# A change to a kernel

A Trainium2 kernel in raw Bass. Each change is traced through the code before it is run; then its result is given, and at the end why.

## The inputs

From the reference program:

~~~python
kernel_name = 'mk_metaformer_d1_conv_nchw512_r2_c18b30'
~~~

The reference program's inputs, by name, type and shape:

~~~text
x: float32 [8, 256, 32, 32]
L0_conv_qkv_w: float32 [768, 256, 1, 1]
L0_conv_agg_dw_w: float32 [768, 1, 5, 5]
L0_conv_agg_pw_w: float32 [768, 8, 1, 1]
L0_conv_proj_w: float32 [256, 512, 1, 1]
L0_conv_bn_gamma: float32 [256]
L0_conv_bn_beta: float32 [256]
L0_conv_bn_mean: float32 [256]
L0_conv_bn_var: float32 [256]
L0_ffn_router_w: float32 [11, 256]
L0_ffn_W1: float32 [6, 256, 341]
L0_ffn_b1: float32 [6, 341]
L0_ffn_W2: float32 [6, 341, 256]
L0_ffn_b2: float32 [6, 256]
~~~

## The kernel

This version passes the check below. Parts that the changes do not touch are left out, as marked.

~~~python
import numpy as np
from contextlib import ExitStack
import concourse.bass as bass
from concourse import mybir
F32 = mybir.dt.float32
F16 = mybir.dt.float16
U32 = mybir.dt.uint32
ALU = mybir.AluOpType
ACT = mybir.ActivationFunctionType
AX_X = mybir.AxisListType.X
P = 128
B, C, HH, WW = 8, 256, 32, 32
T = HH * WW
CT = C // P
QKV = 3 * C
QT = QKV // P
DIM = 8
TAPS = 5
E, F = 6, 341
FT = (E * F + P - 1) // P
NP_ = 11
CH = 512
NCH = T // CH
TT = T // P
HG = P // DIM
RD = P + HG
WB = 2
GB = 4
LAG = 3
X_SCALE, W_SCALE, G_SCALE = 256.0, 64.0, 16.0
LN_C_EPS, LN_T_EPS, ATT_EPS, BN_EPS = 1e-6, 1e-5, 1e-15, 1e-5
CENTER = (TAPS // 2) * TAPS + TAPS // 2
LAST_TAP = CENTER + 1
TAP_ORDER = [CENTER] + [t for t in range(TAPS * TAPS) if t not in (CENTER, LAST_TAP)] + [LAST_TAP]
PAIR_OPS = 2 * TAPS * TAPS + 2
DW_OPS = QT // 2 * PAIR_OPS
def schedule(a, d, c, f):
    o = []
    features = iter(range(NCH * FT if f else 0))
    def second(n):
        o.append(("second", n))
        if n % FT == FT - 1:
            o.append(("final", n // FT))
    def ffn(k):
        for _, n in zip(range(k), features):
            o.append(("ffn", n))
            if n > 0:
                o.append(("gsplit", n - 1))
            if n >= LAG:
                second(n - LAG)
    def qkv(m):
        o.extend(("qkv", m, ch) for ch in range(NCH))
    def agg(*ms):
        o.extend(("agg", m, ch) for m in ms for ch in range(NCH))
    if d:
        qkv(4)
        qkv(5)
    if a:
        o.extend([("squares", 0), ("sums", 0)])
    if a and not d:
        o.append(("weights", 0))
    if c:
        agg(4, 5, 2, 3)
        o.extend([("kv", 1, 0), ("kv", 1, 1), ("mask", 1)])
        agg(0, 1)
    if a:
        o.append(("stats", 0, 0))
    ffn(1)
# ... lines 69 to 103 left out
    if a:
        qkv(0)
        qkv(1)
    ffn(2)
    if c:
        o.append(("logits",))
    ffn(2)
    if c:
        o.append(("exp",))
    ffn(8)
    if a:
        qkv(2)
    ffn(NCH * FT)
    if f:
        o.append(("gsplit", NCH * FT - 1))
        second(NCH * FT - LAG)
# ... lines 120 to 125 left out
BANKED = ("qkv", "agg", "kv", "stats", "rbc", "att", "back", "proj", "tok", "logits", "ffn")
def fills(order):
    return {it: n for n, it in enumerate([it for it in order if it[0] in BANKED])}
def past(s, k):
    return not isinstance(s, int) or s >= k
def build(nc, x, w_qkv, w_dw, w_pw, w_proj, bn, bn_rows, w_router, w1, b1, w2, b2, parts, out):
    with ExitStack() as ctx:
        def sb(name, shape, dt=F32):
            return ctx.enter_context(nc.sbuf_tensor(name, shape, dt))
        def sem(name):
            return ctx.enter_context(nc.semaphore(name))
        wqh, wql = (sb(n, [P, CT, QKV], F16) for n in ("wqh", "wql"))
        w1h, w1l = (sb(n, [P, CT, FT * P], F16) for n in ("w1h", "w1l"))
        w2h, w2l = (sb(n, [P, FT, C], F16) for n in ("w2h", "w2l"))
        wp = sb("wp", [P, 2 * CT, C])
        pw = sb("pw", [P, QT, P])
        dww = sb("dww", [P, QT, TAPS * TAPS])
# ... lines 143 to 157 left out
        yrs = [sb(f"yr{i}", [P, CT, T]) for i in range(2)]
        ths, tls = ([sb(f"{n}{i}", [P, CT, T], F16) for i in range(2)] for n in ("th", "tl"))
        rb = sb("rb", [P, T])
        qkvs = sb("qkvs", [P, QT, T])
        dwo = sb("dwo", [P, QT, T])
        qr = sb("qr", [P, 2, T])
        kt = sb("kt", [P, TT, 2, P])
        vt = sb("vt", [P, TT, 2, P + 2])
        ac = sb("ac", [P, 4, T])
        kvr = sb("kvr", [P, 2, P + 1])
        kvm = sb("kvm", [P, 2, RD])
        den = sb("den", [P, TT, 2, HG])
        sum_b = sb("sum_b", [P, 2, CH])
        hb = sb("hb", [P, GB, CH])
        gh, gl = (sb(n, [P, GB, CH], F16) for n in ("gh", "gl"))
# ... lines 173 to 178 left out
        ix = sb("ix", [P, 8], U32)
# ... lines 180 to 187 left out
        obs = [sb(f"ob{i}", [P, CT]) for i in range(2)]
        w1r = dwo[:, 0:4, :].rearrange("p (k a) n -> p k (a n)", k=CT)
        wqr = dwo[:, 4:6, :].rearrange("p a n -> p (a n)")[:, 0:CT * QKV].rearrange("p (k n) -> p k n", k=CT)
        w2r = ac[:].rearrange("p a (t n) -> p (a t) n", n=C)
        bnr = qr[:, :, 0:C]
        dacc = ctx.enter_context(nc.psum_tensor("dacc", [P, 2, T], F32))
        acc = ctx.enter_context(nc.psum_tensor("acc", [P, CT, CH], F32))
        wbk = [ctx.enter_context(nc.psum_tensor(f"wbk{i}", [P, CH], F32)) for i in range(WB)]
# ... lines 196 to 201 left out
        w2_loaded = sem("w2_loaded")
# ... lines 203 to 211 left out
        w_high = sem("w_high")
        q_split = sem("q_split")
        weights_ready = sem("weights_ready")
        bn_root = sem("bn_root")
        setup_dve = sem("setup_dve")
        bank_filled = sem("bank_filled")
        bank_drained = sem("bank_drained")
# ... lines 219 to 223 left out
        high_made = [sem(f"high_made{i}") for i in range(2)]
        low_made = [sem(f"low_made{i}") for i in range(2)]
        taps = sem("taps")
        kvm_made = [sem(f"kvm_made{i}") for i in range(2)]
        rden_made = [sem(f"rden_made{i}") for i in range(2)]
        att_scaled = [sem(f"att_scaled{i}") for i in range(2)]
        q_relued = sem("q_relued")
# ... lines 231 to 241 left out
        pool_gate = sem("pool_gate")
        dve_gate = sem("dve_gate")
        SEED = 4
        NB = CT * NCH
        ROUTE = 13
        block = ctx.enter_context(nc.Block())
        KINDS = [(1, 0, 0, 0), (1, 1, 0, 0), (1, 1, 1, 0), (1, 1, 1, 1), (0, 1, 1, 1), (0, 0, 1, 1), (0, 0, 0, 1)]
        FULL = KINDS[3]
        ORD = {k: schedule(*k) for k in KINDS}
        FIL = {k: fills(o) for k, o in ORD.items()}
        NF = {k: len(f) for k, f in FIL.items()}
        assert all(n % WB == 0 for n in NF.values()) and B % 2 == 0
        def tail(it):
            return min(NF[k] - (FIL[k][it] + 1) for k in KINDS[:4])
        def run_steps(eng, step):
            base = 0
            for s in range(3):
                step(KINDS[s], s, s % 2, base)
                base += NF[KINDS[s]]
            pairs = (B - 4) // 2
            with eng.Fori(0, pairs) as it:
                step(FULL, it * 2 + 3, 1, it * (2 * NF[FULL]) + base)
                step(FULL, it * 2 + 4, 0, it * (2 * NF[FULL]) + (base + NF[FULL]))
            base += 2 * pairs * NF[FULL]
            for s in range(3 + 2 * pairs, B + 3):
                kind = KINDS[max(3, 4 + s - B)]
                step(kind, s, s % 2, base)
                base += NF[kind]
        @block.sync
        def _(sp):
            sp.dma_start(wqr, w_qkv.rearrange("(k p) n -> p k n", p=P)).then_inc(wq_loaded, 16)
            sp.dma_start(xa[:], x[0].rearrange("(k p) n -> p k n", p=P)).then_inc(x_loaded, 16)
            sp.dma_start(w1r, w1.rearrange("(k p) n -> p k n", p=P)).then_inc(w1_loaded, 16)
            sp.dma_start(rws[:], w_router.rearrange("(k p) n -> p k n", p=P)).then_inc(w1_loaded, 16)
            sp.dma_start(bnc[:], bn).then_inc(bn_loaded, 16)
            for i in range(2):
                sp.dma_start(bnr[:, i, :], bn_rows[i:i + 1, :].to_broadcast([P, C])).then_inc(bn_loaded, 16)
            sp.dma_start(wp[:], w_proj.rearrange("(k p) n -> p k n", p=P)).then_inc(bn_loaded, 16)
            sp.dma_start(w2r, w2.rearrange("(t p) n -> p t n", p=P)).then_inc(w2_loaded, 16)
            sp.dma_start(dww[:], w_dw.rearrange("(k p) n -> p k n", p=P)).then_inc(w_loaded, 16)
            for g in range(HG):
                sp.dma_start(pw[g * DIM:(g + 1) * DIM, :, :], w_pw.rearrange("i (m n) -> i m n", m=QT)
                             ).then_inc(w_loaded, 16)
            sp.dma_start(b2s[:], b2.rearrange("(k p) n -> p k n", p=P)).then_inc(w_loaded, 16)
            sp.dma_start(b1s[:], b1).then_inc(w_loaded, 16)
            sp.dma_start(pws[:], parts.rearrange("p (t n) -> p t n", n=NP_)).then_inc(w_loaded, 16)
            for i in range(2):
                sp.dma_start(yrs[i][:], x[i].rearrange("(k p) n -> p k n", p=P)).then_inc(yr_loaded, 16)
            def step(kind, s, par, base):
                if kind[0] and (not isinstance(s, int) or s < B - 1):
                    sp.wait_ge(normed[0], s * 2 + 2)
                    sp.dma_start(xa[:], x[bass.ds(s + 1, 1)].rearrange("o (k p) n -> p (o k) n", p=P)
                                 ).then_inc(x_loaded, 16)
                if kind[3]:
                    jf = s - 3
                    yr = yrs[1 - par]
                    for c in range(NCH):
                        sp.wait_ge(out_made, jf * NB + (SEED + (c + 1) * CT))
                        sp.dma_start(out[bass.ds(jf, 1), :, c * CH:(c + 1) * CH].rearrange("o (k p) n -> p (o k) n", p=P),
                                     yr[:, :, c * CH:(c + 1) * CH]).then_inc(out_stored, 16)
                    if not isinstance(s, int) or s <= B:
                        sp.wait_ge(out_stored, jf * (16 * NCH) + 16 * NCH)
                        sp.dma_start(yr[:], x[bass.ds(s - 1, 1)].rearrange("o (k p) n -> p (o k) n", p=P)
                                     ).then_inc(yr_loaded, 16)
# ... lines 306 to 308 left out
        def _(pe):
# ... lines 310 to 326 left out
            def step(kind, s, par, base):
# ... lines 328 to 332 left out
                for it in ORD[kind]:
# ... lines 334 to 343 left out
                    if what == "qkv":
                        m, c = it[1:]
                        if m == 0 and c == 0:
                            pe.wait_ge(low_made[0], s * 2 + 2)
                            if kind == KINDS[0]:
                                pe.wait_ge(q_split, 1)
                        last = split_product(b[:], wqh, wql, xh, xl, m, c)
                    elif what == "agg":
                        m, c = it[1:]
                        if m == 4 and c == 0:
                            pe.wait_ge(taps, j * DW_OPS + DW_OPS)
                        if m < 2:
                            last = nc.tensor.matmul(b[:], pw[:, m, :], dwo[:, m, c * CH:(c + 1) * CH],
                                                    start=True, stop=True)
# ... lines 358 to 369 left out
                    elif what == "kv":
                        h, g = it[1:]
                        if g == 0:
                            src = ("agg", 3, NCH - 1) if h else ("tok", TT - 1)
                            pe.wait_ge(bank_drained, base + (FIL[kind][src] + 1))
                        for t in range(TT):
                            last = nc.tensor.matmul(b[:, 0:P + 1], kt[:, t, g, :], vt[:, t, g, 0:P + 1],
                                                    start=(t == 0), stop=(t == TT - 1))
                    elif what == "att":
                        h, t = it[1:]
                        if t == 0:
                            pe.wait_ge(kvm_made[h], (s - 1 - h) * 4 + 4)
                            if h == 0:
                                pe.wait_ge(q_relued, s * 2)
                            else:
                                pe.wait_ge(bank_drained, base + (FIL[kind]["agg", 1, NCH - 1] + 1))
                        for g in range(2):
                            last = nc.tensor.matmul(b[:, g * RD:(g + 1) * RD], qr[:, g, t * P:(t + 1) * P],
                                                    kvm[:, g, :], start=True, stop=True)
# ... lines 389 to 395 left out
                    elif what == "proj":
                        c, m = it[1:]
                        if c == 0 and m == 0:
                            pe.wait_ge(bank_drained, base + (FIL[kind]["back", 1, NCH - 1, 1] + 1))
                        for k in range(2 * CT):
                            last = nc.tensor.matmul(b[:], wp[:, k, m * P:(m + 1) * P], ac[:, k, c * CH:(c + 1) * CH],
                                                    start=(k == 0), stop=(k == 2 * CT - 1))
                    elif what == "stats":
                        L, i = it[1:]
# ... lines 405 to 429 left out
            def split_product(dst, wh, wl, dh, dl, m, c):
                parts = [(w, d, k) for w, d in ((wh, dh), (wh, dl), (wl, dh)) for k in range(CT)]
                for i, (w, d, k) in enumerate(parts):
                    last = nc.tensor.matmul(dst, w[:, k, m * P:(m + 1) * P], d[:, k, c * CH:(c + 1) * CH],
                                            start=(i == 0), stop=(i == len(parts) - 1))
                return last
            def second(kind, jf, base, f):
                c, t = f // FT, f % FT
                pe.wait_ge(g_low, jf * (NCH * FT) + (f + 1))
                if t == 0:
                    pe.wait_ge(acc_drained, jf * NB + (SEED + c * CT))
                for m in range(CT):
                    for i, (w, d) in enumerate(((w2h, gh), (w2h, gl), (w2l, gh))):
                        last = nc.tensor.matmul(acc[:, m, :], w[:, t, m * P:(m + 1) * P], d[:, f % GB, :],
                                                start=(t == 0 and i == 0), stop=(t == FT - 1 and i == 2),
                                                skip_group_check=True)
                if t == FT - 1:
                    last.then_inc(summed_up, 1)
            run_steps(pe, step)
        @block.scalar
        def _(act):
            act.wait_ge(consts_made, 1)
            act.sem_inc(acc_drained, SEED)
            def step(kind, s, par, base):
# ... lines 454 to 459 left out
                for it in ORD[kind]:
                    what = it[0]
                    if what == "weights":
                        if it[1] == 0:
                            act.wait_ge(q_centred, 4)
                            nc.scalar.activation(wqh[:], wqr, ACT.Copy, scale=W_SCALE).then_inc(q_high, 1)
                            act.wait_ge(setup_dve, 2)
                            nc.scalar.activation(bnr[:, 1, :], bnr[:, 1, :], ACT.Sqrt).then_inc(bn_root, 1)
                            nc.scalar.activation(bnc[:, 3, :], bnc[:, 3, :], ACT.Sqrt).then_inc(bn_root, 1)
                        else:
                            act.wait_ge(w1_centred, 4)
                            nc.scalar.activation(w1h[:], w1r, ACT.Copy, scale=W_SCALE).then_inc(w_high, 1)
                            act.wait_ge(w2_loaded, 16)
                            nc.scalar.activation(w2h[:], w2r, ACT.Copy, scale=W_SCALE).then_inc(w_high, 1)
                        continue
                    if what == "high":
                        L = it[1]
                        for m in range(CT):
                            act.wait_ge(normed[L], (j if L else s) * 2 + (m + 1))
                            nc.scalar.activation((ths[par] if L else xh)[:, m, :], nrm[:, m, :], ACT.Copy
                                                 ).then_inc(high_made[L], 1)
# ... lines 481 to 490 left out
                    if what == "squares":
                        L = it[1]
# ... lines 493 to 535 left out
                    if what == "qkv":
                        m, c = it[1:]
                        if c == 0 and m % 2 == 0:
                            if m == 4 and past(s, 2):
                                act.wait_ge(taps, s * DW_OPS - DW_OPS)
                            if m < 4 and past(s, 1):
                                act.wait_ge(taps, s * DW_OPS - DW_OPS + (m // 2 + 1) * PAIR_OPS)
                            if m == 0 and past(s, 1):
                                act.wait_ge(q_relued, s * 2)
                        last = nc.scalar.activation(qkvs[:, m, c * CH:(c + 1) * CH], b[:], ACT.Copy,
                                                    scale=1.0 / (X_SCALE * W_SCALE))
# ... lines 547 to 567 left out
                        last = nc.scalar.activation(den[:, t, :, :], bt[:, :, P:RD], ACT.Copy, bias=ATT_EPS)
                    elif what == "back":
                        h, c, g = it[1:]
                        last = nc.scalar.activation(ac[:, 2 * h + g, c * CH:(c + 1) * CH], b[:], ACT.Copy)
                    elif what == "proj":
                        c, m = it[1:]
                        if c > 0:
                            act.wait_ge(y_made, j * NB + (c * CT + m - 1))
                        elif kind[3]:
                            act.wait_ge(out_made, jf * NB + SEED)
# ... lines 578 to 596 left out
        def _(pool):
            chain = [0]
            def after(ins):
                chain[0] += 1
                ins.then_inc(setup_pool, 1)
                pool.wait_ge(setup_pool, chain[0])
# ... lines 603 to 620 left out
            def norm_sums(L, s, jj, src):
                if L == 0:
                    pool.wait_ge(x_loaded, jj * 16 + 16)
                else:
                    pool.wait_ge(y_made, jj * NB + NB)
                if past(s, 3):
                    pool.wait_ge(u_made, s * 2 - 4)
                nc.gpsimd.tensor_tensor(rb[:, :], src[:, 0, :], src[:, 1, :], ALU.add).then_inc(summed[L], 1)
                pool.wait_ge(squared[L], jj * 2 + 2)
                nc.gpsimd.tensor_tensor(nrm[:, 0, :], nrm[:, 0, :], nrm[:, 1, :], ALU.add).then_inc(summed[L], 1)
# ... lines 631 to 647 left out
            def norm_apply(L, src, kind, base):
                pool.wait_ge(bank_drained, base + (FIL[kind]["rbc", L, NCH - 1] + 1))
                for m in range(CT):
                    nc.gpsimd.tensor_tensor(nrm[:, m, :], src[:, m, :], rb[:, :], ALU.mult).then_inc(normed[L], 1)
            def mask_kv(h, kind, base):
                pool.wait_ge(bank_drained, base + (FIL[kind]["kv", h, 1] + 1))
                pool.sem_inc(pool_gate, 1)
                for g in range(2):
                    nc.gpsimd.tensor_tensor(kvm[:, g, 0:P], kvr[:, g, 0:P], blk[:], ALU.mult).then_inc(kvm_made[h], 1)
                    nc.gpsimd.tensor_scalar(kvm[:, g, P:RD], hm[:], kvr[:, g, P:P + 1], 0.0, ALU.mult, ALU.add
                                            ).then_inc(kvm_made[h], 1)
            def scale_att(h, jj):
                for c in range(NCH):
                    pool.wait_ge(rden_made[h], jj * 2 + (c + 1))
                    tl = slice(c * (CH // P), (c + 1) * (CH // P))
                    v = kt[:, tl].rearrange("p t g (h i) -> p (t g h) i", i=DIM)
                    r = den[:, tl].rearrange("p t g h -> p (t g h)").unsqueeze(2).to_broadcast([P, CH // P * 2 * HG, DIM])
                    nc.gpsimd.tensor_tensor(v, v, r, ALU.mult).then_inc(att_scaled[h], 1)
            def lows(L, jj, high, low):
                for m in range(CT):
                    pool.wait_ge(high_made[L], jj * 2 + (m + 1))
                    nc.gpsimd.tensor_tensor(low[:, m, :], nrm[:, m, :], high[:, m, :], ALU.subtract
                                            ).then_inc(low_made[L], 1)
            def step(kind, s, par, base):
                j = s - 2
                jf = s - 3
                for it in ORD[kind]:
                    what = it[0]
                    if what == "sums":
                        norm_sums(it[1], s, (s, j)[it[1]], (xa, yrs[par])[it[1]])
                    elif what == "low":
                        L = it[1]
                        lows(L, (s, j)[L], (xh, ths[par])[L], (xl, tls[par])[L])
                    elif what == "rnorm":
                        norm_scale(it[1], (s, j)[it[1]], (LN_C_EPS, LN_T_EPS)[it[1]], kind, base)
                    elif what == "apply":
                        L = it[1]
                        norm_apply(L, (xa, yrs[par])[L], kind, base)
                    elif what == "mask":
                        mask_kv(it[1], kind, base)
                    elif what == "scale":
                        scale_att(it[1], s - 1 - it[1])
                    elif what == "proj":
                        c, m = it[1:]
                        if c == 0 and m == 0:
                            pool.wait_ge(yr_loaded, j * 16 + 16)
                        pool.wait_ge(bank_drained, base + (FIL[kind][it] + 1))
                        v = yrs[par][:, m, c * CH:(c + 1) * CH]
                        nc.gpsimd.tensor_tensor(v, v, sum_b[:, m, :], ALU.add).then_inc(y_made, 1)
                    elif what == "final":
                        c = it[1]
                        for m in range(CT):
                            pool.wait_ge(acc_drained, jf * NB + (SEED + c * CT + m + 1))
                            v = yrs[1 - par][:, m, c * CH:(c + 1) * CH]
                            nc.gpsimd.tensor_tensor(v, v, sum_b[:, m, :], ALU.add).then_inc(out_made, 1)
                    elif what == "gsplit":
                        f = it[1]
                        pool.wait_ge(g_scaled, jf * (NCH * FT) + (f + 1))
                        nc.gpsimd.tensor_tensor(gl[:, f % GB, :], hb[:, f % GB, :], gh[:, f % GB, :], ALU.subtract
                                                ).then_inc(g_low, 1)
            run_steps(pool, step)
        @block.vector
        def _(dve):
# ... lines 711 to 735 left out
            nc.vector.tensor_tensor(wp[:], wp[:], bnr[:, 0, :].unsqueeze(1).to_broadcast([P, 2 * CT, C]), ALU.mult
                                    ).then_inc(setup_dve, 1)
            dve.wait_ge(setup_dve, 7)
            nc.vector.tensor_tensor(pbias[:], bnc[:, 1, :], bnc[:, 2, :], ALU.subtract).then_inc(setup_dve, 1)
            dve.wait_ge(w_high, 1)
            nc.vector.scalar_tensor_tensor(out=w1l[:], in0=w1r, scalar=W_SCALE, in1=w1h[:],
                                           op0=ALU.mult, op1=ALU.subtract).then_inc(setup_dve, 1)
            dve.wait_ge(w_high, 2)
            nc.vector.scalar_tensor_tensor(out=w2l[:], in0=w2r, scalar=W_SCALE, in1=w2h[:],
                                           op0=ALU.mult, op1=ALU.subtract).then_inc(setup_dve, 1)
            dve.wait_ge(consts_made, 1)
            dve.wait_ge(w_loaded, 16 * (4 + HG))
            nc.vector.tensor_tensor(pw[:], pw[:], blk[:].unsqueeze(1).to_broadcast([P, QT, P]), ALU.mult
                                    ).then_inc(setup_dve, 1)
            dve.wait_ge(setup_dve, 12)
            nc.vector.memset(rt[:], 0.0).then_inc(weights_ready, 1)
            def rden_task(h, c, j, par, kind, base):
                dve.wait_ge(bank_drained, base + (FIL[kind]["att", h, (c + 1) * (CH // P) - 1] + 1))
                tl = slice(c * (CH // P), (c + 1) * (CH // P))
                nc.vector.reciprocal(den[:, tl], den[:, tl]).then_inc(rden_made[h], 1)
            def max_task(j, kind, base):
                dve.wait_ge(bank_drained, base + (FIL[kind]["logits",] + 1))
                dve.sem_inc(dve_gate, 1)
                nc.vector.max(mx[:], lg[:]).then_inc(route, 1)
                dve.wait_ge(route, j * ROUTE + 1)
                dve.sem_inc(dve_gate, 1)
                nc.vector.max_index(ix[:], mx[:], lg[:]).then_inc(route, 1)
                nc.vector.tensor_scalar(rt[:, 0:1], mx[:, 0:1], -1.0, None, ALU.mult).then_inc(max_made, 1)
            def route_task(j):
                dve.wait_ge(exp_made, j * 2 + 2)
                nc.vector.reciprocal(rt[:, 4:5], rt[:, 1:2]).then_inc(route, 1)
                dve.wait_ge(route, j * ROUTE + 3)
                nc.vector.tensor_scalar(rt[:, 6:8], rt[:, 2:4], rt[:, 4:5], None, ALU.mult, ALU.add,
                                        accum_out=rt[:, 8:9]).then_inc(route, 1)
                nc.vector.tensor_copy(rt[:, 12:14], ix[:, 0:2]).then_inc(route, 1)
                dve.wait_ge(route, j * ROUTE + 5)
                nc.vector.reciprocal(rt[:, 9:10], rt[:, 8:9]).then_inc(route, 1)
                dve.wait_ge(route, j * ROUTE + 6)
                nc.vector.tensor_scalar(rt[:, 10:12], rt[:, 6:8], rt[:, 9:10], None, ALU.mult).then_inc(route, 1)
                dve.wait_ge(route, j * ROUTE + 7)
                for i in range(2):
                    ins = nc.vector.tensor_scalar(wsel[:, i, :], iota11[:], rt[:, 12 + i:13 + i], rt[:, 10 + i:11 + i],
                                                  ALU.is_equal, ALU.mult)
                ins.then_inc(route, 1)
                dve.wait_ge(route, j * ROUTE + 8)
                nc.vector.tensor_tensor(wsel[:, 0, :], wsel[:, 0, :], wsel[:, 1, :], ALU.add).then_inc(route, 1)
                dve.wait_ge(route, j * ROUTE + 9)
            def ew_task(j, par):
                nc.vector.tensor_tensor(ewt[:], pws[:], wsel[:, 0, :].unsqueeze(1).to_broadcast([P, FT + E, NP_]),
                                        ALU.mult).then_inc(ew_chain, 1)
                dve.wait_ge(ew_chain, j * 2 + 1)
                nc.vector.reduce_sum(ewr[:], ewt[:], axis=AX_X).then_inc(ew_chain, 1)
                dve.wait_ge(ew_chain, j * 2 + 2)
                nc.vector.scalar_tensor_tensor(out=ews[par][:], in0=ewr[:], scalar=1e-6, in1=ewr[:],
                                               op0=ALU.is_gt, op1=ALU.mult).then_inc(route, 1)
                dve.wait_ge(route, j * ROUTE + 10)
                nc.vector.tensor_tensor(obt[:], b2s[:], ews[par][:, FT:FT + E].unsqueeze(1).to_broadcast([P, CT, E]),
                                        ALU.mult).then_inc(route, 1)
                dve.wait_ge(route, j * ROUTE + 11)
                nc.vector.reduce_sum(obs[par][:], obt[:], axis=AX_X).then_inc(route, 1)
                dve.wait_ge(route, j * ROUTE + 12)
                nc.vector.tensor_scalar(ewg[par][:], ews[par][:], G_SCALE, None, ALU.mult).then_inc(route, 1)
            TASKS = {37: (2, lambda *a: rden_task(1, 0, *a)), 40: (2, lambda *a: rden_task(1, 1, *a)),
                     87: (1, lambda *a: rden_task(0, 0, *a)), 90: (1, lambda *a: rden_task(0, 1, *a)),
                     118: (2, lambda j, p, k, b: max_task(j, k, b)),
                     126: (2, lambda j, p, k, b: (route_task(j), ew_task(j, p)))}
            def step(kind, s, par, base):
                j = s - 2
                if not kind[1]:
                    for t in sorted(TASKS):
                        stage, task = TASKS[t]
                        if kind[stage]:
                            task(j, par, kind, base)
                    return
                d = (s - 1) * DW_OPS
                n = 0
                for pair in range(QT // 2):
                    for i, tap in enumerate(TAP_ORDER + [None]):
                        if tap is not None:
                            dy, dx = tap // TAPS - TAPS // 2, tap % TAPS - TAPS // 2
                        oy, iy, ny = max(0, -dy), max(0, dy), HH - abs(dy)
                        ox, ixx, nx = max(0, -dx), max(0, dx), WW - abs(dx)
                        for m in (2 * pair, 2 * pair + 1):
                            if n in TASKS and kind[TASKS[n][0]]:
                                TASKS[n][1](j, par, kind, base)
                            a3 = dacc[:, m % 2, :].rearrange("p (y x) -> p y x", x=WW)
                            o3 = dwo[:, m, :].rearrange("p (y x) -> p y x", x=WW)
                            i3 = qkvs[:, m, :].rearrange("p (y x) -> p y x", x=WW)
                            w = dww[:, m, tap:tap + 1] if tap is not None else None
                            if n > 0 or past(s, 2):
                                if n > 1 or past(s, 2):
                                    dve.wait_ge(taps, d + (n - 1))
                            if i == 0:
                                if m % 2 == 0:
                                    if pair < 2:
                                        dve.wait_ge(bank_drained, base - tail(("qkv", 2 * pair + 1, NCH - 1)))
                                    else:
                                        dve.wait_ge(bank_drained, base + (FIL[kind]["qkv", 5, NCH - 1] + 1))
                                ins = nc.vector.tensor_scalar(dacc[:, m % 2, :], qkvs[:, m, :], w, None, ALU.mult)
                            elif tap is None:
                                ins = nc.vector.tensor_copy(o3[:, :, WW - 1:WW], a3[:, :, WW - 1:WW])
                            else:
                                dst = a3
                                if tap == LAST_TAP:
                                    dst = o3
                                    if kind[2] and m % 2 == 0:
                                        dve.wait_ge(bank_filled, base + (FIL[kind]["agg", 2 * pair + 1, NCH - 1] + 1))
                                ins = nc.vector.scalar_tensor_tensor(
                                    out=dst[:, oy:oy + ny, ox:ox + nx], in0=i3[:, iy:iy + ny, ixx:ixx + nx], scalar=w,
                                    in1=a3[:, oy:oy + ny, ox:ox + nx], op0=ALU.mult, op1=ALU.add)
                            ins.then_inc(taps, 1)
                            n += 1
            run_steps(dve, step)
# ... lines 849 to 863 left out
def kernel(x, L0_conv_qkv_w, L0_conv_agg_dw_w, L0_conv_agg_pw_w, L0_conv_proj_w, L0_conv_bn_gamma, L0_conv_bn_beta,
# ... lines 865 to 867 left out
    def by_part(a):
        a = np.asarray(a)
        return a.reshape(C // DIM, 3, DIM, -1).transpose(1, 0, 2, 3).reshape(QKV, -1)
# ... lines 871 to 874 left out
    w2 = np.zeros((FT * P, C), np.float32)
# ... lines 876 to 895 left out
    args = [nc.dram_tensor(n, a.shape, F32, kind="ExternalInput").ap() for n, a in arrays.items()]
    out = nc.dram_tensor("out", (B, C, T), F32, kind="ExternalOutput").ap()
# ... lines 898 to 901 left out
~~~

## The check

Each version is built for the chip and then run in the instruction-level simulator with its race detector on. The run must end, and the outputs must be finite and agree with the reference within bounds. A version can fail by a data race, a semaphore race, a deadlock, NaN or inf, wrong values, a read of memory that it has not written, or a refusal by the build. The simulator fills memory that was never written with NaN and refuses most reads of bytes that still belong to an earlier tile. The race detector takes semaphore waits and drains, with what follows from them, as order. Queue order serves between TensorE's matmuls and transposes, except in the row-tile case below; on another engine it does not order a compute instruction's write after an earlier compute instruction's read, whatever the distance. It also counts as data races, when nothing orders them, two engines on one PSUM bank and 32-partition quadrant, reads included; two matmuls from different row tiles of one tiling mode into one bank and quadrant; and two Pool instructions in which different Q7 cores both read or both write the same 16 partitions, the cores being counted from each operand's start partition. A wait on an engine's compute instruction covers its earlier compute instructions. Most reads of SBUF or PSUM bytes last written under another tensor's name are refused, padding included.

## Change 1, to the kernel above

~~~diff
--- before.py
+++ after.py
@@ -31,9 +31,15 @@
 LN_C_EPS, LN_T_EPS, ATT_EPS, BN_EPS = 1e-6, 1e-5, 1e-15, 1e-5
 CENTER = (TAPS // 2) * TAPS + TAPS // 2
 LAST_TAP = CENTER + 1
-TAP_ORDER = [CENTER] + [t for t in range(TAPS * TAPS) if t not in (CENTER, LAST_TAP)] + [LAST_TAP]
-PAIR_OPS = 2 * TAPS * TAPS + 2
-DW_OPS = QT // 2 * PAIR_OPS
+BASE_TAPS = [CENTER + TAPS, CENTER - TAPS, CENTER - 1, CENTER + 2 * TAPS, CENTER - 2 * TAPS, CENTER - 2,
+             CENTER + TAPS + 1, CENTER - TAPS - 1]
+def base_taps(first, m):
+    return (0 if m < 2 else len(BASE_TAPS)) if first else 3
+def tap_order(first, pair):
+    skip = BASE_TAPS[:base_taps(first, 2 * pair)] + [CENTER, LAST_TAP]
+    return [CENTER] + [t for t in range(TAPS * TAPS) if t not in skip] + [LAST_TAP, None]
+def tap_ops(first, pair):
+    return sum(2 * len(tap_order(first, p)) for p in range(pair))
 def schedule(a, d, c, f):
     o = []
     features = iter(range(NCH * FT if f else 0))
@@ -42,16 +48,23 @@
         if n % FT == FT - 1:
             o.append(("final", n // FT))
     def ffn(k):
-        for _, n in zip(range(k), features):
-            o.append(("ffn", n))
-            if n > 0:
-                o.append(("gsplit", n - 1))
-            if n >= LAG:
-                second(n - LAG)
+        for _ in range(k):
+            n = next(features, None)
+            if n is not None:
+                o.append(("ffn", n))
+                if n > 0:
+                    o.append(("gsplit", n - 1))
+                if n >= LAG:
+                    second(n - LAG)
+            o.extend(waiting[:at_a_time])
+            del waiting[:at_a_time]
     def qkv(m):
         o.extend(("qkv", m, ch) for ch in range(NCH))
     def agg(*ms):
         o.extend(("agg", m, ch) for m in ms for ch in range(NCH))
+    first = d and not c
+    waiting = [("base", 1, m, i) for m in range(2, QT) for i in range(base_taps(first, m))] if d else []
+    at_a_time = 4 if first else 1
     if d:
         qkv(4)
         qkv(5)
@@ -60,9 +73,8 @@
     if a and not d:
         o.append(("weights", 0))
     if c:
-        agg(4, 5, 2, 3)
+        agg(4, 5)
         o.extend([("kv", 1, 0), ("kv", 1, 1), ("mask", 1)])
-        agg(0, 1)
     if a:
         o.append(("stats", 0, 0))
     ffn(1)
@@ -104,6 +116,10 @@
     if a:
         qkv(0)
         qkv(1)
+    if d:
+        agg(0, 1)
+    o.extend(waiting)
+    waiting = [("base", 0, m, i) for m in range(2) for i in range(base_taps(not d, m))] if a else []
     ffn(2)
     if c:
         o.append(("logits",))
@@ -113,6 +129,8 @@
     ffn(8)
     if a:
         qkv(2)
+    if d:
+        agg(2, 3)
     ffn(NCH * FT)
     if f:
         o.append(("gsplit", NCH * FT - 1))
@@ -163,9 +181,10 @@
         qr = sb("qr", [P, 2, T])
         kt = sb("kt", [P, TT, 2, P])
         vt = sb("vt", [P, TT, 2, P + 2])
-        ac = sb("ac", [P, 4, T])
+        ac = sb("ac", [P, 2, T])
         kvr = sb("kvr", [P, 2, P + 1])
         kvm = sb("kvm", [P, 2, RD])
+        tapb = sb("tapb", [P, 2, T])
         den = sb("den", [P, TT, 2, HG])
         sum_b = sb("sum_b", [P, 2, CH])
         hb = sb("hb", [P, GB, CH])
@@ -188,7 +207,7 @@
         obs = [sb(f"ob{i}", [P, CT]) for i in range(2)]
         w1r = dwo[:, 0:4, :].rearrange("p (k a) n -> p k (a n)", k=CT)
         wqr = dwo[:, 4:6, :].rearrange("p a n -> p (a n)")[:, 0:CT * QKV].rearrange("p (k n) -> p k n", k=CT)
-        w2r = ac[:].rearrange("p a (t n) -> p (a t) n", n=C)
+        w2r = [yr[:].rearrange("p a (t n) -> p (a t) n", n=C) for yr in yrs]
         bnr = qr[:, :, 0:C]
         dacc = ctx.enter_context(nc.psum_tensor("dacc", [P, 2, T], F32))
         acc = ctx.enter_context(nc.psum_tensor("acc", [P, CT, CH], F32))
@@ -224,6 +243,8 @@
         high_made = [sem(f"high_made{i}") for i in range(2)]
         low_made = [sem(f"low_made{i}") for i in range(2)]
         taps = sem("taps")
+        tap_scaled = sem("tap_scaled")
+        tap_added = sem("tap_added")
         kvm_made = [sem(f"kvm_made{i}") for i in range(2)]
         rden_made = [sem(f"rden_made{i}") for i in range(2)]
         att_scaled = [sem(f"att_scaled{i}") for i in range(2)]
@@ -253,6 +274,28 @@
         assert all(n % WB == 0 for n in NF.values()) and B % 2 == 0
         def tail(it):
             return min(NF[k] - (FIL[k][it] + 1) for k in KINDS[:4])
+        def is_first(j):
+            return isinstance(j, int) and j == 0
+        def taps_done(j, pair):
+            if is_first(j):
+                return tap_ops(True, pair)
+            return j * tap_ops(False, QT // 2) + (tap_ops(True, QT // 2) - tap_ops(False, QT // 2)
+                                                  + tap_ops(False, pair))
+        def base_done(j, m):
+            def before(first, m):
+                return sum(base_taps(first, i) for i in range(m))
+            if is_first(j):
+                return before(True, m)
+            return j * before(False, QT) + (before(True, QT) - before(False, QT) + before(False, m))
+        def drained_qkv(kind, base, d, m):
+            if d == 1 and m < 4:
+                return base - tail(("qkv", m, NCH - 1))
+            return base + (FIL[kind]["qkv", m, NCH - 1] + 1)
+        def clip(tap):
+            dy, dx = tap // TAPS - TAPS // 2, tap % TAPS - TAPS // 2
+            oy, iy, ny = max(0, -dy), max(0, dy), HH - abs(dy)
+            ox, ix, nx = max(0, -dx), max(0, dx), WW - abs(dx)
+            return (slice(oy, oy + ny), slice(ox, ox + nx)), (slice(iy, iy + ny), slice(ix, ix + nx))
         def run_steps(eng, step):
             base = 0
             for s in range(3):
@@ -277,7 +320,8 @@
             for i in range(2):
                 sp.dma_start(bnr[:, i, :], bn_rows[i:i + 1, :].to_broadcast([P, C])).then_inc(bn_loaded, 16)
             sp.dma_start(wp[:], w_proj.rearrange("(k p) n -> p k n", p=P)).then_inc(bn_loaded, 16)
-            sp.dma_start(w2r, w2.rearrange("(t p) n -> p t n", p=P)).then_inc(w2_loaded, 16)
+            for i in range(2):
+                sp.dma_start(w2r[i], w2.rearrange("(i t p) n -> i p t n", p=P, i=2)[i]).then_inc(w2_loaded, 16)
             sp.dma_start(dww[:], w_dw.rearrange("(k p) n -> p k n", p=P)).then_inc(w_loaded, 16)
             for g in range(HG):
                 sp.dma_start(pw[g * DIM:(g + 1) * DIM, :, :], w_pw.rearrange("i (m n) -> i m n", m=QT)
@@ -285,6 +329,7 @@
             sp.dma_start(b2s[:], b2.rearrange("(k p) n -> p k n", p=P)).then_inc(w_loaded, 16)
             sp.dma_start(b1s[:], b1).then_inc(w_loaded, 16)
             sp.dma_start(pws[:], parts.rearrange("p (t n) -> p t n", n=NP_)).then_inc(w_loaded, 16)
+            sp.wait_ge(weights_ready, 1)
             for i in range(2):
                 sp.dma_start(yrs[i][:], x[i].rearrange("(k p) n -> p k n", p=P)).then_inc(yr_loaded, 16)
             def step(kind, s, par, base):
@@ -350,8 +395,9 @@
                         last = split_product(b[:], wqh, wql, xh, xl, m, c)
                     elif what == "agg":
                         m, c = it[1:]
-                        if m == 4 and c == 0:
-                            pe.wait_ge(taps, j * DW_OPS + DW_OPS)
+                        if m % 2 == 0 and c == 0:
+                            jj = j if m == 4 else s - 1
+                            pe.wait_ge(taps, taps_done(jj, m // 2 + 1))
                         if m < 2:
                             last = nc.tensor.matmul(b[:], pw[:, m, :], dwo[:, m, c * CH:(c + 1) * CH],
                                                     start=True, stop=True)
@@ -370,7 +416,7 @@
                     elif what == "kv":
                         h, g = it[1:]
                         if g == 0:
-                            src = ("agg", 3, NCH - 1) if h else ("tok", TT - 1)
+                            src = ("agg", 5, NCH - 1) if h else ("tok", TT - 1)
                             pe.wait_ge(bank_drained, base + (FIL[kind][src] + 1))
                         for t in range(TT):
                             last = nc.tensor.matmul(b[:, 0:P + 1], kt[:, t, g, :], vt[:, t, g, 0:P + 1],
@@ -381,8 +427,6 @@
                             pe.wait_ge(kvm_made[h], (s - 1 - h) * 4 + 4)
                             if h == 0:
                                 pe.wait_ge(q_relued, s * 2)
-                            else:
-                                pe.wait_ge(bank_drained, base + (FIL[kind]["agg", 1, NCH - 1] + 1))
                         for g in range(2):
                             last = nc.tensor.matmul(b[:, g * RD:(g + 1) * RD], qr[:, g, t * P:(t + 1) * P],
                                                     kvm[:, g, :], start=True, stop=True)
@@ -398,7 +442,8 @@
                         if c == 0 and m == 0:
                             pe.wait_ge(bank_drained, base + (FIL[kind]["back", 1, NCH - 1, 1] + 1))
                         for k in range(2 * CT):
-                            last = nc.tensor.matmul(b[:], wp[:, k, m * P:(m + 1) * P], ac[:, k, c * CH:(c + 1) * CH],
+                            last = nc.tensor.matmul(b[:], wp[:, k, m * P:(m + 1) * P],
+                                                    (ac, qr)[k // CT][:, k % CT, c * CH:(c + 1) * CH],
                                                     start=(k == 0), stop=(k == 2 * CT - 1))
                     elif what == "stats":
                         L, i = it[1:]
@@ -469,8 +514,27 @@
                         else:
                             act.wait_ge(w1_centred, 4)
                             nc.scalar.activation(w1h[:], w1r, ACT.Copy, scale=W_SCALE).then_inc(w_high, 1)
-                            act.wait_ge(w2_loaded, 16)
-                            nc.scalar.activation(w2h[:], w2r, ACT.Copy, scale=W_SCALE).then_inc(w_high, 1)
+                            act.wait_ge(w2_loaded, 32)
+                            for i in range(2):
+                                nc.scalar.activation(w2h[:, i * (FT // 2):(i + 1) * (FT // 2)], w2r[i], ACT.Copy,
+                                                     scale=W_SCALE).then_inc(w_high, 1)
+                        continue
+                    if what == "base":
+                        d, m, i = it[1:]
+                        jj = s - d
+                        done = base_done(jj, m)
+                        x3 = qkvs[:, m, :].rearrange("p (y x) -> p y x", x=WW)
+                        w = dww[:, m, BASE_TAPS[i]:BASE_TAPS[i] + 1]
+                        if i == 0:
+                            act.wait_ge(bank_drained, drained_qkv(kind, base, d, m))
+                            (oy, ox), (iy, ix) = clip(BASE_TAPS[0])
+                            d3 = dwo[:, m, :].rearrange("p (y x) -> p y x", x=WW)
+                            ins = nc.scalar.activation(d3[:, oy, :], x3[:, iy, :], ACT.Copy, scale=w)
+                        else:
+                            if not (is_first(jj) and done == 0 and i == 1):
+                                act.wait_ge(tap_added, done + (i - 1))
+                            ins = nc.scalar.activation(tapb[:, i % 2, :], qkvs[:, m, :], ACT.Copy, scale=w)
+                        ins.then_inc(tap_scaled, 1)
                         continue
                     if what == "high":
                         L = it[1]
@@ -537,9 +601,9 @@
                         m, c = it[1:]
                         if c == 0 and m % 2 == 0:
                             if m == 4 and past(s, 2):
-                                act.wait_ge(taps, s * DW_OPS - DW_OPS)
+                                act.wait_ge(taps, taps_done(j, 3))
                             if m < 4 and past(s, 1):
-                                act.wait_ge(taps, s * DW_OPS - DW_OPS + (m // 2 + 1) * PAIR_OPS)
+                                act.wait_ge(taps, taps_done(s - 1, m // 2 + 1))
                             if m == 0 and past(s, 1):
                                 act.wait_ge(q_relued, s * 2)
                         last = nc.scalar.activation(qkvs[:, m, c * CH:(c + 1) * CH], b[:], ACT.Copy,
@@ -568,7 +632,7 @@
                         last = nc.scalar.activation(den[:, t, :, :], bt[:, :, P:RD], ACT.Copy, bias=ATT_EPS)
                     elif what == "back":
                         h, c, g = it[1:]
-                        last = nc.scalar.activation(ac[:, 2 * h + g, c * CH:(c + 1) * CH], b[:], ACT.Copy)
+                        last = nc.scalar.activation((ac, qr)[h][:, g, c * CH:(c + 1) * CH], b[:], ACT.Copy)
                     elif what == "proj":
                         c, m = it[1:]
                         if c > 0:
@@ -675,6 +739,20 @@
                     what = it[0]
                     if what == "sums":
                         norm_sums(it[1], s, (s, j)[it[1]], (xa, yrs[par])[it[1]])
+                    elif what == "base":
+                        d, m, i = it[1:]
+                        done = base_done(s - d, m)
+                        pool.wait_ge(tap_scaled, done + (i + 1))
+                        d3 = dwo[:, m, :].rearrange("p (y x) -> p y x", x=WW)
+                        if i == 0:
+                            pool.sem_inc(pool_gate, 1)
+                            ins = nc.gpsimd.memset(d3[:, HH - 1:HH, :], 0.0)
+                        else:
+                            pool.wait_ge(tap_added, done + i)
+                            (oy, ox), (iy, ix) = clip(BASE_TAPS[i])
+                            t3 = tapb[:, i % 2, :].rearrange("p (y x) -> p y x", x=WW)
+                            ins = nc.gpsimd.tensor_tensor(d3[:, oy, ox], d3[:, oy, ox], t3[:, iy, ix], ALU.add)
+                        ins.then_inc(tap_added, 1)
                     elif what == "low":
                         L = it[1]
                         lows(L, (s, j)[L], (xh, ths[par])[L], (xl, tls[par])[L])
@@ -740,14 +818,16 @@
             dve.wait_ge(w_high, 1)
             nc.vector.scalar_tensor_tensor(out=w1l[:], in0=w1r, scalar=W_SCALE, in1=w1h[:],
                                            op0=ALU.mult, op1=ALU.subtract).then_inc(setup_dve, 1)
-            dve.wait_ge(w_high, 2)
-            nc.vector.scalar_tensor_tensor(out=w2l[:], in0=w2r, scalar=W_SCALE, in1=w2h[:],
-                                           op0=ALU.mult, op1=ALU.subtract).then_inc(setup_dve, 1)
+            dve.wait_ge(w_high, 3)
+            for i in range(2):
+                tl = slice(i * (FT // 2), (i + 1) * (FT // 2))
+                nc.vector.scalar_tensor_tensor(out=w2l[:, tl], in0=w2r[i], scalar=W_SCALE, in1=w2h[:, tl],
+                                               op0=ALU.mult, op1=ALU.subtract).then_inc(setup_dve, 1)
             dve.wait_ge(consts_made, 1)
             dve.wait_ge(w_loaded, 16 * (4 + HG))
             nc.vector.tensor_tensor(pw[:], pw[:], blk[:].unsqueeze(1).to_broadcast([P, QT, P]), ALU.mult
                                     ).then_inc(setup_dve, 1)
-            dve.wait_ge(setup_dve, 12)
+            dve.wait_ge(setup_dve, 13)
             nc.vector.memset(rt[:], 0.0).then_inc(weights_ready, 1)
             def rden_task(h, c, j, par, kind, base):
                 dve.wait_ge(bank_drained, base + (FIL[kind]["att", h, (c + 1) * (CH // P) - 1] + 1))
@@ -795,10 +875,10 @@
                 nc.vector.reduce_sum(obs[par][:], obt[:], axis=AX_X).then_inc(route, 1)
                 dve.wait_ge(route, j * ROUTE + 12)
                 nc.vector.tensor_scalar(ewg[par][:], ews[par][:], G_SCALE, None, ALU.mult).then_inc(route, 1)
-            TASKS = {37: (2, lambda *a: rden_task(1, 0, *a)), 40: (2, lambda *a: rden_task(1, 1, *a)),
-                     87: (1, lambda *a: rden_task(0, 0, *a)), 90: (1, lambda *a: rden_task(0, 1, *a)),
-                     118: (2, lambda j, p, k, b: max_task(j, k, b)),
-                     126: (2, lambda j, p, k, b: (route_task(j), ew_task(j, p)))}
+            TASKS = {30: (2, lambda *a: rden_task(1, 0, *a)), 33: (2, lambda *a: rden_task(1, 1, *a)),
+                     76: (1, lambda *a: rden_task(0, 0, *a)), 79: (1, lambda *a: rden_task(0, 1, *a)),
+                     104: (2, lambda j, p, k, b: max_task(j, k, b)),
+                     112: (2, lambda j, p, k, b: (route_task(j), ew_task(j, p)))}
             def step(kind, s, par, base):
                 j = s - 2
                 if not kind[1]:
@@ -807,42 +887,38 @@
                         if kind[stage]:
                             task(j, par, kind, base)
                     return
-                d = (s - 1) * DW_OPS
+                jj = s - 1
+                first = is_first(jj)
+                d = taps_done(jj, 0)
                 n = 0
                 for pair in range(QT // 2):
-                    for i, tap in enumerate(TAP_ORDER + [None]):
-                        if tap is not None:
-                            dy, dx = tap // TAPS - TAPS // 2, tap % TAPS - TAPS // 2
-                        oy, iy, ny = max(0, -dy), max(0, dy), HH - abs(dy)
-                        ox, ixx, nx = max(0, -dx), max(0, dx), WW - abs(dx)
+                    for tap in tap_order(first, pair):
                         for m in (2 * pair, 2 * pair + 1):
                             if n in TASKS and kind[TASKS[n][0]]:
                                 TASKS[n][1](j, par, kind, base)
                             a3 = dacc[:, m % 2, :].rearrange("p (y x) -> p y x", x=WW)
                             o3 = dwo[:, m, :].rearrange("p (y x) -> p y x", x=WW)
                             i3 = qkvs[:, m, :].rearrange("p (y x) -> p y x", x=WW)
-                            w = dww[:, m, tap:tap + 1] if tap is not None else None
-                            if n > 0 or past(s, 2):
-                                if n > 1 or past(s, 2):
-                                    dve.wait_ge(taps, d + (n - 1))
-                            if i == 0:
-                                if m % 2 == 0:
-                                    if pair < 2:
-                                        dve.wait_ge(bank_drained, base - tail(("qkv", 2 * pair + 1, NCH - 1)))
-                                    else:
-                                        dve.wait_ge(bank_drained, base + (FIL[kind]["qkv", 5, NCH - 1] + 1))
-                                ins = nc.vector.tensor_scalar(dacc[:, m % 2, :], qkvs[:, m, :], w, None, ALU.mult)
-                            elif tap is None:
+                            if not first or n > 1:
+                                dve.wait_ge(taps, d + (n - 1))
+                            if tap is None:
                                 ins = nc.vector.tensor_copy(o3[:, :, WW - 1:WW], a3[:, :, WW - 1:WW])
+                            elif tap == CENTER:
+                                w = dww[:, m, tap:tap + 1]
+                                dve.wait_ge(bank_drained, drained_qkv(kind, base, 1, m))
+                                if base_taps(first, m):
+                                    dve.wait_ge(tap_added, base_done(jj, m + 1))
+                                    ins = nc.vector.scalar_tensor_tensor(out=dacc[:, m % 2, :], in0=qkvs[:, m, :],
+                                                                         scalar=w, in1=dwo[:, m, :],
+                                                                         op0=ALU.mult, op1=ALU.add)
+                                else:
+                                    ins = nc.vector.tensor_scalar(dacc[:, m % 2, :], qkvs[:, m, :], w, None, ALU.mult)
                             else:
-                                dst = a3
-                                if tap == LAST_TAP:
-                                    dst = o3
-                                    if kind[2] and m % 2 == 0:
-                                        dve.wait_ge(bank_filled, base + (FIL[kind]["agg", 2 * pair + 1, NCH - 1] + 1))
+                                (oy, ox), (iy, ix) = clip(tap)
+                                dst = o3 if tap == LAST_TAP else a3
                                 ins = nc.vector.scalar_tensor_tensor(
-                                    out=dst[:, oy:oy + ny, ox:ox + nx], in0=i3[:, iy:iy + ny, ixx:ixx + nx], scalar=w,
-                                    in1=a3[:, oy:oy + ny, ox:ox + nx], op0=ALU.mult, op1=ALU.add)
+                                    out=dst[:, oy, ox], in0=i3[:, iy, ix], scalar=dww[:, m, tap:tap + 1],
+                                    in1=a3[:, oy, ox], op0=ALU.mult, op1=ALU.add)
                             ins.then_inc(taps, 1)
                             n += 1
             run_steps(dve, step)
~~~

### Trace

1. Hunks in order.
 - `BASE_TAPS`, `base_taps`, `tap_order`, `tap_ops` replace the fixed counts.
 - `schedule`: "base" items trickle out of `waiting`; `agg(0,1)` and `agg(2,3)` move to the end of the sample's own step.
 - Memory: `ac` shrinks to two planes, `tapb` is new, and `w2r` moves to `yrs`.
 - Semaphores `tap_scaled` and `tap_added`; helpers `taps_done`, `base_done`, `drained_qkv`, `clip`.
 - SP: two w2 loads and a `weights_ready` wait.
 - PE: new agg waits, kv source agg 5, the att(1) wait dropped, proj reads `(ac, qr)`.
 - ACT: split w2h, base scaling, new taps waits, back(1) into `qr`.
 - Pool: base memset and adds.
 - DVE: w2l halves, count 13, TASKS renumbered, CENTER adds `dwo`, the `bank_filled` wait removed.

2. Counts. CENTER=12, LAST_TAP=13, BASE_TAPS=[17,7,11,22,2,10,18,6], all distinct from 12 and 13. A normal pair has 1+20+1+1=23 entries, 46 ops, 138 per sample. In the first sample pair 0 has 26 entries, 52 ops; pairs 1 and 2 have 18 entries, 36 ops each; total 124. `taps_done(1,0)` = 138+(124-138) = 124, which matches. Highest task index 112 is below 124, so every task index is reached in step 1 too. For bases, the first sample gives 8*4=32 and later ones 18. `base_done(1,0)` = 18+14 = 32, and `base_done(2,0)` = 50 = 32+18. Counts agree.

3. Does the emission order match `base_done`? Step 0 has `waiting=[]` and then `base_taps(True, m<2)=0` items. Step 1 emits sample 0's m=2..5 (32 items), flushes with `o.extend(waiting)`, then sample 1's m=0,1 (6). Step 2 emits sample 1's m=2..5 (12). Samples are therefore in count order. `del waiting[:at_a_time]` is no rebinding, so the closure sees the later list. The last `ffn(NCH * FT)` drains any rest.

4. Space and w2. `ac` loses 2*1024*4 = 8 KiB, `tapb` adds 8 KiB. FT = ceil(2046/128) = 16; each `yrs` holds 2048 floats = 8 tiles of 256, so two halves fit. `w2_loaded` reaches 32. `w_high` is 1 + 2 = 3, and DVE waits for 3. One extra `setup_dve` increment makes 13. The x loads into `yrs` follow `sp.wait_ge(weights_ready, 1)`, whose memset comes after both w2l halves; ACT's reads are covered by `w_high`. That closes the reuse.

5. Can that SP wait deadlock? It holds back x[1], requested in step 0. weights_ready needs ACT's ("weights",1), whose place in the schedule is left out. If it stands in step 0, x[0] was already sent and nothing is circular. The printed lines show no cycle.

6. Does ACT read `dww` or overwrite `w1r` (dwo planes 0..3) too early in step 1? `act` has no printed wait on w_loaded. However, SP issues x[1] only after weights_ready, after DVE's `w_loaded` wait and w1l read. In step 1 ("squares", 0) precedes the first base item on ACT and consumes x[1]; its wait is in left-out lines, but it reads that load. wqr in planes 4,5 is covered by q_split through the drained qkv. The order follows from the new SP wait.

7. Base first trip, sample 0, m=2. i=0: tap 17 is dy=1, dx=0, so rows 0..30 are written from rows 1..31; Pool clears row 31 after `tap_scaled >= 1`. All of plane 2 is thus written. i=1: ACT skips the wait and fills tapb[1]; Pool waits tap_scaled 2 and tap_added 1, then adds the clipped area. i=2 fills tapb[0] after tap_added 1. i=3 reuses tapb[1] after tap_added 2, the completion of i=1. Next m=3: done=8, i=1 waits tap_added 8, freeing both slots. In the middle, sample 1 m=0: done=32, i=1 waits 32. Last, sample 7 m=5: done = 7*18+14+15 = 155, last add takes it to 158, which DVE awaits through `base_done(7,6)`. Pool operands are all SBUF and start at partition 0, so each core keeps its own partitions.

8. With the `bank_filled` wait gone, who protects dwo from the older agg reads? For m=0,1, order has agg(0,1) before the base items of the next sample; ACT consumes agg's banks before writing dwo. For m=2,3 agg(2,3) sits at the end of the step before; for m=4,5 agg(4,5) opens the same step. DVE's LAST_TAP write follows CENTER's `tap_added` wait, hence ACT's write, hence the matmuls. Sample 0 with no base in m=0,1 has no older agg. No gap here.

9. qkvs: ACT's base read before ACT's later qkv write. The write waits `taps_done`; those taps waited tap_added, and Pool waited tap_scaled, so the read is ordered. `drained_qkv` for d=1, m<4 uses the smallest tail, a value at or past the needed drain and never past `base`.

10. DVE CENTER: in0 qkvs, in1 dwo, both SBUF from partition 0, output PSUM `dacc`; legal. dacc reuse across pairs is held by `taps >= d + (n - 1)`. Tap 13 fills columns 0..30 and the None copy column 31.

11. Deadlock among DVE, Pool and ACT. DVE n=46 and n=47 need bases m=2 and m=3; rden(0) stands at n=76. If all those bases came after ("scale",0) in the order, there would be a cycle; the remaining ffn calls are in left-out lines, while ffn(1) already releases some before them. The flush precedes ("logits",), so n=92 does not depend on max_task at 104. PE agg(0,1) needs only pair 0, agg(2,3) pair 1, with rden(0) ahead of both. No printed cycle.

12. kt, vt, qr lifetimes. agg(2,3) writes kt late in step s; kv(1) in step s+1 waits agg 5's drain, which covers ACT's earlier writes. att(1) loses its agg-1 wait, but kvm_made[1] goes through the drain of kv(1,1), later on ACT than agg(0,1). back(1) writes qr after ACT has consumed att(1), and proj waits for back(1)'s drain. The relu that refills qr for att(0) must come after proj; its place is left out, so only that proj already preceded back(0)'s overwrite of ac is sure.

13. Weighing: no printed line gives a fault. The riskiest new access is ACT's first write of dwo plane 2 with dww as scale in step 1, closed by `sp.wait_ge(weights_ready, 1)` ahead of the x[1] load. Next is qr's reuse by back(1), partly unseen. The forecast is a pass, with residual doubt on the hidden schedule positions.

Verdict before the run: it passes the check (chance of passing: 70 in 100).

### Result

The version passed the check.

## Why change 1 passed

A near version failed with a data race:

~~~text
RaceCondition: Single-core race (core 0)
WRITE(tapb) without proper synchronization with prior op READ(tapb) which is Pool instruction #651, but this WRITE is only synchronized with Pool instructions through #646.
Prior Instruction I-10377 :  PL TensorTensor wait:S[tap_added]>=157 out=[dt.float32@dwo_set+5121:[[6144, 128], [32, 32], [1, 31]]] in=[dt.float32@dwo_set+5121:[[6144, 128], [32, 32], [1, 31]], dt.float32@tapb_set:[[2048, 128], [32, 32], [1, 31]]] op=AluOpType.add  update:S[tap_added]++1
[cut]
~~~

From that version to this one:

~~~diff
--- before.py
+++ after.py
@@ -120,6 +120,5 @@
         agg(0, 1)
     o.extend(waiting)
-    if a:
-        waiting = [("base", 0, m, i) for m in range(2) for i in range(base_taps(not d, m))]
+    waiting = [("base", 0, m, i) for m in range(2) for i in range(base_taps(not d, m))] if a else []
     ffn(2)
     if c:
~~~

The easiest place to break was the clearing of `waiting` after `o.extend(waiting)`. In the step that filters the last sample (7), kind `(0, 1, 1, 1)` has d set but a clear. `if a else []` then empties the list, so each base item is emitted once and `base_done` equals the true count.

The near version rebinds only under `if a:`. The flushed items stay in `waiting`, and the following `ffn` calls emit them again. Their waits use old totals that are already met.

The message fits. Its prior read waits `tap_added` 157 = `base_done(7, 5)` 155 + 2, with dwo offset 5121 = 5*1024 + 1, so it is m=5, i=2 reading slot 0; its own increment makes 158. A repeated i=2 write for sample 7 waits for at most 156, short of that read. The distance from #646 to #651 is five, other Pool instructions being counted between; only m=5, i=2 is still in `waiting` at the flush, so the writer is likely that repeated item, whose wait is for 156 (155 + 1). The part of the message shown does not print the writing instruction.

The rule is the checker's, which takes semaphore waits as order, and the message shows it: a wait orders only the increments it counts, so a reused threshold orders nothing newer. A repeated add whose plane is not rewritten first could also count its tap twice (not run).

On a chip. No chip run of this version is shown, and a pass in the simulator leaves that open.

The trace in hindsight. The forecast was right. Steps 3 and 7 decided it: emission in count order, and both `tapb` slots freed by `tap_added`. Step 3 covered steps 0 to 2, whose kinds all have a set, but not the kind with a clear and d set, where `if a else []` matters; the near run shows that hole.

Step 11 is false in "with rden(0) ahead of both": rden(0) stands at 76 and 79, while pair 0 ends after op 45 (51 in the first sample). It precedes only the end of pair 1. agg(0,1) needs only pair 0, so the conclusion stands.

Steps 5, 6, 11 and 12 rested partly on left-out lines: the place of ("weights", 1), the squares wait, the other `ffn` calls and the relu. The pass settles these doubts for the simulator.

To carry over. When a schedule flushes a queue of deferred items and later calls still drain that queue, check for every step kind, the final ones too, that the flush also empties it. Semaphore thresholds computed from item indices give an item emitted twice no order after anything newer than the increments they count.
